# A change to a kernel

A Trainium2 kernel in Tile. Each change is traced through the code before it is run; then its result is given, and at the end why.

## The inputs

From the reference program:

~~~python
kernel_name = 'mk_seq_postln_d1_jaxref_r4_fa05a4'
~~~

The reference program's inputs, by name, type and shape:

~~~text
L0_attn_x: float32 [8, 1024, 256]
L0_attn_Wq: float32 [256, 256]
L0_attn_bq: float32 [256]
L0_attn_Wk: float32 [256, 256]
L0_attn_bk: float32 [256]
L0_attn_Wv: float32 [256, 256]
L0_attn_bv: float32 [256]
L0_attn_Wo: float32 [256, 256]
L0_attn_bo: float32 [256]
L0_ffn_router_w0: float32 [256, 32]
L0_ffn_wg0: float32 [32, 256, 128]
L0_ffn_wu0: float32 [32, 256, 128]
L0_ffn_wd0: float32 [32, 128, 256]
L0_ffn_router_w1: float32 [256, 32]
L0_ffn_wg1: float32 [32, 256, 128]
L0_ffn_wu1: float32 [32, 256, 128]
L0_ffn_wd1: float32 [32, 128, 256]
~~~

## The kernel

This version passes the check below. Parts that the changes do not touch are left out, as marked.

~~~python
from collections import defaultdict
from contextlib import ExitStack, nullcontext
import numpy as np
import concourse.bass as bass
import concourse.tile as tile
from concourse import mybir
from concourse.bass import ds, ts
from concourse.masks import make_identity
from concourse._compat import with_exitstack
F32 = mybir.dt.float32
F32R = mybir.dt.float32r
BF16 = mybir.dt.bfloat16
I32 = mybir.dt.int32
U32 = mybir.dt.uint32
AF = mybir.ActivationFunctionType
ALU = mybir.AluOpType
AX = mybir.AxisListType
P = 128
B, L, D = 8, 1024, 256
H, DH = 16, 16
E, HID, TOPK = 32, 128, 2
NG = H // 4
NTB = L // P
NT = B * NTB
NV = B * 2 * NG
CAP = B * L
BLK = 128
NBLK = B * L * TOPK // BLK + E
LEVELS = (2, 4, 6, 7, 8)
DONE = {b: (b * L * TOPK + E * (BLK - 1)) // BLK for b in LEVELS}
EARLY = ((B - 1) * L * TOPK - E * (BLK - 1)) // BLK
RUN = NBLK - E // 2
NOWHERE = 1 << 22
EPS = 1e-5
SPB = 2 * NG * NTB
NS = B * SPB
LEAD = 5
FIRST = 3
DMA = 4
MAX, TABLES, TAIL, MAKE, SCATTER, PARTS = range(6)
RATES = {"pe": (0.28, 0.7), "dve": (0.14, 0.8), "act": (0.2, 0.8), "pool": (1.25, 1.5)}
LAST_RATES = {**RATES, "dve": (0.28, 0.8)}
END_RATES = {"pe": (0.4, 0.7), "dve": (1.0, 1.0), "act": (0.3, 0.8), "pool": (1.25, 1.5)}
BLOCK_RATES = {"pe": (0.35, 0.7), "dve": (0.42, 0.8), "act": (0.4, 0.8), "pool": (0.31, 1.1)}
PINNED = True
KQ = 96
QPARTS = (0, 1, 2, 0, 1, 0)
KPARTS = (0, 0, 0, 1, 1, 2)
def bc(ap, axis, n):
    ap = ap.unsqueeze(axis)
    shape = list(ap.shape)
    shape[axis] = n
    return ap.to_broadcast(shape)
@with_exitstack
def postln_attn_moe_kernel(ctx: ExitStack, tc: tile.TileContext, x, xt, w, small, bo, wgu0, wd0, wgu1, wd1,
                           rope, out):
    nc = tc.nc
    PSUM = bass.MemoryType.PSUM
    const = ctx.enter_context(tc.tile_pool(name="const", bufs=1))
    dram = ctx.enter_context(tc.tile_pool(name="dram", bufs=1, space=bass.MemoryType.DRAM))
    xs = [dram.tile([E * CAP, D], F32, name=f"xs{g}") for g in range(2)]
    md = [dram.tile([E * CAP, 2], F32, name=f"md{g}") for g in range(2)]
    yk = [dram.tile([2 * B * L + NBLK * BLK, D], F32, name=f"yk{g}") for g in range(2)]
    yd = dram.tile([B * L, D], F32, name="yd")
    qd = [dram.tile([H, 2, 6, DH // 2, L], BF16, name=f"qd{i}") for i in range(2)]
    kd = [dram.tile([H, 2, 6, DH // 2, L], BF16, name=f"kd{i}") for i in range(2)]
    avd = [dram.tile([H, 32, L], F32, name=f"avd{i}") for i in range(2)]
    rzd = [dram.tile([P, 64], F32, name=f"rzd{i}") for i in range(2)]
    xv = x.rearrange("b l d -> (b l) d").rearrange("(t p) d -> p t d", p=P)
    ydv = yd.rearrange("(t p) d -> p t d", p=P)
    order = tc.keep_in_program_order
    def load(dst, src):
        return order(nc.sync.dma_start(dst, src))
    class InOrder:
        pinned = False
        def __init__(self, engine):
            self.engine, self.last = engine, {}
        def __getattr__(self, name):
            f = getattr(self.engine, name)
            def traced(*a, **k):
                i = f(*a, **k)
                self.last.pop("other", None)
                self.last["other"] = i.ins
                return order(i) if InOrder.pinned else i
            return traced
    pe, act, dve, gps = (InOrder(e) for e in (nc.tensor, nc.scalar, nc.vector, nc.gpsimd))
    def scatter_rows(kind, out, rows, src):
        last = [i for k, i in gps.last.items() if k != kind]
        with tc.issue_after(last[-1]) if last else nullcontext():
            ins = nc.gpsimd.indirect_dma_start(out=out[:, :], out_offset=bass.IndirectOffsetOnAxis(ap=rows, axis=0),
                                               in_=src, in_offset=None).ins
        gps.last.pop(kind, None)
        gps.last[kind] = ins
        return ins
    ident = const.tile([P, P], F32, name="ident")
    make_identity(nc, ident)
    epsc = const.tile([P, 1], F32, name="epsc")
    nc.vector.memset(epsc, EPS)
    iota_e = const.tile([P, E], F32, name="iota_e")
    nc.gpsimd.iota(iota_e, pattern=[[1, E]], base=0, channel_multiplier=0,
                   allow_small_or_imprecise_dtypes=True)
    iota_p = const.tile([P, 1], F32, name="iota_p")
    nc.gpsimd.iota(iota_p, pattern=[[1, 1]], base=0, channel_multiplier=1,
                   allow_small_or_imprecise_dtypes=True)
    count = const.tile([P, 2 * E], F32, name="count")
    nc.vector.memset(count, 0.0)
    make, attn, after, rest, final = (ExitStack() for _ in range(5))
    def pool(stack, name, bufs, side="left", **kw):
        return stack.enter_context(tc.tile_pool(name=name, bufs=bufs, side=side, **kw))
    t2, t4 = pool(rest, "t2", 3, "right"), pool(rest, "t4", 4, "right")
    t1, w4 = pool(after, "t1", 1, "right"), pool(after, "w4", 4, "right")
    a1, a2, a3 = (pool(attn, f"a{i}", i, "right") for i in (1, 2, 3))
    qs, ks, vt, free = [None] * 3, [None] * 3, [None] * 2, {}
    def ring(stack, i):
        r = pool(stack, f"ring{i}", 1, "right")
        qs[i] = r.tile([KQ + 3, 4, 512], BF16, name=f"qs{i}")
        ks[i] = r.tile([KQ + 3, 2, 4, 512], BF16, name=f"ks{i}")
    def values_of(stack, i):
        vt[i] = pool(stack, f"vt{i}", 1, "right").tile([P, NTB, H, DH + 1], F32, name=f"vt{i}")
# ... lines 120 to 123 left out
        free[step] = ExitStack()
        what(free[step], i)
    wpool = pool(make, "wpool", 1)
    cs = wpool.tile([P, 2, L], F32, name="cs")
    wqT, wkT = ([wpool.tile([P, 2, 2, P], F32R, name=f"w{n}T{i}") for i in range(2)] for n in "qk")
    wvT = [wpool.tile([P, 2, D], F32R, name=f"wvT{i}") for i in range(2)]
    bqc = wpool.tile([P, 2], F32, name="bqc")
    bkc = wpool.tile([P, 2], F32, name="bkc")
    zero = wpool.tile([P, D], F32, name="zero")
    nowhere = wpool.tile([P, E, 2], F32, name="nowhere")
    identb = a1.tile([P, P], BF16, name="identb")
    nc.vector.tensor_copy(identb, ident)
    woT = [t1.tile([P, 2, D], F32R, name=f"woT{i}") for i in range(2)]
    wr = t1.tile([P, 2, 2 * E], F32, name="wr")
    bob = t1.tile([P, D], F32, name="bob")
    iota_k = t1.tile([P, 2], F32, name="iota_k")
    nc.gpsimd.iota(iota_k, pattern=[[1, 2]], base=0, channel_multiplier=0,
                   allow_small_or_imprecise_dtypes=True)
    onesb = t1.tile([P, P], BF16, name="onesb")
    nc.vector.memset(onesb, 1.0)
    before = t1.tile([P, P], BF16, name="before")
# ... lines 145 to 147 left out
    iota_t = t1.tile([P, NT], F32, name="iota_t")
# ... lines 149 to 156 left out
    def ps2(name):
        return p2.tile([P, 2, 512], F32, tag="p2", name=name)
    def bank(name, dt=F32):
        return p1.tile([P, 512], dt, tag="p1", name=name)
    xin = {}
    def load_x(b, half):
        xin[b, half] = w4k.tile([P, 2, 512], F32, tag="xin", name=f"xin{b}_{half}")
        load(xin[b, half], xt[b, half])
    def split(hi, lo, src):
        nc.scalar.copy(hi, src)
        nc.vector.tensor_tensor(lo, src, hi, ALU.subtract)
    av = pa.tile([P, 512], F32, name="av")
    nc.vector.memset(av, 0.0)
    with tc.tile_pool(name="wload", bufs=1) as wl:
        wn = wl.tile([P, 4, 2, D], F32, name="wn")
# ... lines 172 to 174 left out
        sm = wl.tile([P, 6], F32, name="sm")
# ... lines 176 to 178 left out
        bo1 = wl.tile([P, D], F32, name="bo1")
# ... lines 180 to 185 left out
        for n, dst in enumerate((wkT, wqT, wvT, woT)):
            split(*(t if n >= 2 else t.rearrange("p c a m -> p c (a m)") for t in dst), wn[:, n])
        bvr = wl.tile([P, 2, P], F32, name="bvr")
# ... lines 189 to 191 left out
        ps = ps2("psbo")
# ... lines 193 to 203 left out
    def zeros(g, q):
        def first(a):
            return a.rearrange("(e n) d -> n e d", e=E)[0:P]
        load(first(xs[g])[:, ts(q, 8), :], bc(zero, 1, 8))
        if q == 0:
            load(first(md[g]), nowhere)
    xT, raw, pt = {}, {}, {}
    def products(out, lhs, rhs, part):
        steps = [(i, j, c) for i, j in ((0, 0), (0, 1), (1, 0)) for c in range(2)]
        for n, (i, j, c) in enumerate(steps):
            if n % part == 0:
                yield int(n > 0), dict(pe=0.64)
            pe.matmul(out, lhs(i, c), rhs(j, c), start=n == 0, stop=n == len(steps) - 1)
    def split_x(b, half, eng):
        x = xin.pop((b, half))
        hi, lo = xT[b, half] = [xp.tile([P, 2, 512], F32R, tag=f"xT{i}", name=f"xT{b}_{half}_{i}") for i in range(2)]
        for c in range(2):
            yield 1, dict(act=0.5)
            act.copy(hi[:, c, :], x[:, c, :])
        for c in range(2):
            yield 1, dict(pool=1.2)
            eng.tensor_tensor(lo[:, c, :], x[:, c, :], hi[:, c, :], ALU.subtract)
    def project_qk(b, op, half):
        r = raw[b, op, half] = rp.tile([P, 2, 512], F32, tag="raw", name=f"raw{b}_{op}_{half}")
        x = xT[b, half]
        w, bias = ((wqT, bqc), (wkT, bkc))[op]
        for a in range(2):
            yield 1, dict(bank=1)
            ps = bank(f"psqk{b}_{op}_{half}_{a}")
            yield from products(ps, lambda i, c: w[i][:, c, a, :], lambda j, c: x[j][:, c, :], 3)
            yield 0, dict(act=0.57, bank=-1)
            act.activation(r[:, a, :], ps, AF.Identity, bias=bias[:, a : a + 1])
    def project_v(b, half):
        x = xT[b, half]
        for t in (0, 2):
            yield 1, dict(bank=1)
            ps = bank(f"psv{b}_{half}_{t}").rearrange("p (t d) -> p t d", t=2)
            for k in range(2):
                yield k, {}
                yield from products(ps[:, k, :], lambda i, c: x[i][:, c, ts(t + k, P)], lambda j, c: wvT[j][:, c, :], 6)
            yield 0, dict(act=0.48, bank=-1)
            act.copy(vt[b % 2][:, ds(half * 4 + t, 2), :, 0:DH], ps.rearrange("p t (h i) -> p t h i", h=H))
    def rotate(b, op, half, eng):
        r = raw.pop((b, op, half))
        t = w4k.tile([P, 2, 512], F32, tag="rt", name=f"rt{b}_{op}_{half}")
        h, m, l = pt[b, op, half] = [ptp.tile([P, 2, 512], BF16, tag="pt", name=f"pt{b}_{op}_{half}_{i}")
                                     for i in range(3)]
        cos, sin = (cs[:, i, ts(half, 512)] for i in range(2))
        for dst, by in ((t, sin), (r, cos)):
# ... lines 253 to 259 left out
        for dst, a, b in ((m, r, h), (r, r, h), (l, r, m)):
            yield 0, dict(pool=2.1)
            eng.tensor_tensor(dst, a, b, ALU.subtract)
    def store_parts(b, op, half, heads=range(H)):
        src = pt[b, op, half]
        dst, parts = ((qd, QPARTS), (kd, KPARTS))[op]
        rows = ds(heads.start * 8, len(heads) * 8)
        for i in sorted(range(6), key=lambda i: parts[i]):
            load(dst[b % 2][heads.start : heads.stop, half, i], src[parts[i]][rows].rearrange("p a t -> p (a t)"))
    def unit(v):
        b, i = divmod(v, 2 * NG)
        return b, *divmod(i, NG)
    def load_stack(v, op):
        b, half, g = unit(v)
        src, dst = ((qd, qs[v % 3]), (kd, ks[v % 3]))[op]
        for i in range(2) if op else (half,):
            load(dst[0:KQ, i] if op else dst[0:KQ],
                 src[b % 2][ts(g, 4), i].rearrange("h b i (a t) -> (b i a) h t", a=2))
    negm = {}
    def max_tile(m):
        v, k = divmod(m, 2 * NTB)
        t, j = divmod(k, 4)
        if k == 0:
            negm[v] = a2.tile([P, 4, NTB // 2], F32, tag="negm", name=f"negm{v}")
        ps = ps2(f"psm{v}_{k}")
        for c in range(2):
            pe.matmul(ps[:, c, :], qs[v % 3][0:KQ, j, ts(t, P)],
                      ks[v % 3][0:KQ, c, j, :], start=True, stop=True)
        dve.tensor_reduce(negm[v][:, j, t : t + 1], ps.rearrange("p a n -> p (a n)"), AX.X,
                          ALU.max, negate=True)
    def finish_max(v):
        yield 0, {}
        n = negm.pop(v)
        p = a2.tile([P, 3, 4, NTB // 2], BF16, tag="negp", name=f"negp{v}")
# ... lines 294 to 301 left out
        ps = bank(f"psn{v}", BF16)[0:48, 0:P]
        pe.transpose(ps, p.rearrange("p s j t -> p (s j t)"), identb)
        yield 0, dict(act=0.16, bank=-1)
        nm = a2.tile([48, P], BF16, tag="nm", name=f"nm{v}")
# ... lines 306 to 308 left out
    def score(v, c, j, wide):
        if j == 0:
            es[v, c] = a3.tile([P, 4, 512], F32, tag="es", name=f"es{v}_{c}")
        if wide and j % 2:
            return
        n = 2 if wide else 1
        name = f"pss{v}_{c}_{j}"
        ps = ps2(name) if wide else bank(name).rearrange("p (n q) -> p n q", n=1)
        for i in range(n):
            pe.matmul(ps[:, i, :], ks[v % 3][:, c // 4, j + i, ts(c % 4, P)], qs[v % 3][:, j + i, :], start=True, stop=True)
        act.activation(es[v, c][:, j : j + n, :], ps, AF.Exp, scale=DH ** -0.5)
    def values(v, c):
        b, half, g = unit(v)
        e = es.pop((v, c))
        for j in range(4):
            pe.matmul(av[ds(32 * j, DH + 1), :], vt[b % 2][:, c, 4 * g + j, :], e[:, j, :],
                      start=(c == 0), stop=(c == NTB - 1))
    def keep_values(v, c):
        b, half, g = unit(v)
        if c == NTB - 1:
            ev = a2.tile([P, 512], F32, tag="ev", name=f"ev{v}")
            act.copy(ev, av)
            left["act"] = min(left["act"] - 0.48, 0)
            load(avd[b % 2][ts(g, 4), :, ts(half, 512)], ev)
# ... lines 333 to 337 left out
        eng.tensor_single_scalar(t.bitcast(I32), v.bitcast(I32), 1, op=ALU.logical_shift_right)
# ... lines 339 to 350 left out
    NH = NTB // 2
    S = 2 * NH
    def tail(b, half):
        nm = f"{b}_{half}"
        tiles = ds(b * NTB + half * NH, NH)
        def small(pool, shape, tag, dt=F32):
            return pool.tile(shape, dt, tag=tag, name=f"{tag}{nm}")
        side, on = (gps, "pool") if b < B - 1 else (dve, "dve")
        def cost(us):
            return {on: us * (2 if on == "pool" else 1)}
        copy, cp = (act.copy, "act") if b < B - 1 else (dve.tensor_copy, "dve")
        yield 0, {}
        src = avd[b % 2][:, :, ts(half, 512)]
# ... lines 364 to 368 left out
        last = (b, half) == (B - 1, 1)
        keep = pool(final, "t2b", 1) if last else t2
        rows = small(keep, [P, NH, D], "rows")
# ... lines 372 to 391 left out
        st = small(t1, [P, NH, 6], "bst")
# ... lines 393 to 478 left out
        ps = bank(f"psk{nm}")
# ... lines 480 to 498 left out
        if last:
            flow(SCATTER, 2 * (NS + 1 + EARLY), scatter(b, rows, mt, spos, (1,)))
    def scatter(b, rows, mt, spos, groups):
        yield 1, {}
        for g in groups:
            for dst, name in ((xs, "rows"), (md, "meta")):
                for t in range(NH):
                    for k in range(2):
                        yield (t == 0 and k == 0), dict(pool=1.04)
                        i = (t * 2 + g) * 2 + k
                        sca = scatter_rows("rows", dst[g], spos[:, i : i + 1],
                                           rows[:, t, :] if dst is xs else mt[:, t, g, k, :])
                        tc.declare_no_dep(sca, group=f"{name}{g}", reason="each row has a slot of its own")
                        tc.add_to_no_dep_group(f"{name}{g}", sca)
                        if b == B - 1 and g == 0:
                            tc.declare_no_dep(sca, group="early", reason="these blocks were full before")
                            tc.add_to_no_dep_group("late", sca)
    E2 = 2 * E
    upto, same = (t1.tile([E2, E2], F32, name=n) for n in ("upto", "same"))
    grp = t1.tile([E2, 2, P], F32, name="grp")
    iota_b, ind, pos = (t1.tile([E2, NBLK], F32, name=n) for n in ("iota_b", "ind", "pos"))
    base_e, up = (t1.tile([E2, 1], F32, name=n) for n in ("base_e", "up"))
    nc.gpsimd.memset(upto, 1.0)
    nc.gpsimd.affine_select(out=upto, in_=upto, compare_op=ALU.is_ge, fill=0.0, base=0,
                            pattern=[[1, E2]], channel_multiplier=-1)
    nc.gpsimd.memset(upto[0:E, E:E2], 0.0)
    nc.gpsimd.memset(grp, 0.0)
    nc.gpsimd.memset(same, 0.0)
    for g in range(2):
        nc.gpsimd.memset(grp[ts(g, E), g, :], 1.0)
        nc.gpsimd.memset(same[ts(g, E), ts(g, E)], 1.0)
    nc.gpsimd.iota(iota_b, pattern=[[1, NBLK]], base=0, channel_multiplier=0,
                   allow_small_or_imprecise_dtypes=True)
    nc.gpsimd.iota(base_e, pattern=[[1, 1]], base=0, channel_multiplier=CAP,
                   allow_small_or_imprecise_dtypes=True)
    nc.vector.tensor_scalar_add(base_e[E:E2], base_e[E:E2], float(-E * CAP))
    nc.vector.memset(up[0:E], 0.0)
    nc.vector.memset(up[E:E2], float(BLK - 1))
    table, used = {}, []
    def numbers(nm, what, src, n, row, dst):
        yield 1, dict(pe=0.5, bank=1)
        ps = bank(f"pst{nm}{what}")[:, 0 : 2 * NBLK].rearrange("p (g n) -> p g n", g=2)
        for g in range(len(dst)):
            pe.matmul(ps[:, g, 0:n], grp[:, g, :], src[:, 0:n], start=True, stop=True)
        yield 0, dict(dve=0.5, bank=-1)
        for g, (d, i) in enumerate(dst):
            dve.tensor_scalar(d, ps[row, g, i:n], *{"e": (1.0 / CAP, 0.0), "r": (1.0, 0.0), "o": (1.0, float(BLK))}[what],
                              op0=ALU.mult, op1=ALU.add)
    def tables(level):
        last = level == len(LEVELS) - 1
        cols = t1.tile([E2, 8], F32, tag="cols", name=f"cols{level}")
        cnt, nb, ends, first, off, lim = (cols[:, i : i + 1] for i in range(6))
        nbi = t1.tile([E2, 1], I32, tag="nbi", name=f"nbi{level}")
        upto_now = t1.tile([E2, 1], F32, tag=f"used{level % 2}", name=f"used{level}")
        t, i, p = (t1.tile([E2, NBLK], F32, tag=f"r{i}", name=f"r{level}_{i}") for i in range(3))
        if level == 0:
            i, p = ind, pos
        yield 0, dict(dve=0.5)
        dve.tensor_tensor(t[:, 0:E2], count[0:E2], ident[0:E2, 0:E2], ALU.mult)
        dve.tensor_reduce(cnt, t[:, 0:E2], AX.X, ALU.add)
        yield 0, dict(dve=0.4)
        if last:
            dve.tensor_scalar_add(nbi, cnt, float(BLK - 1))
        else:
            dve.tensor_tensor(nbi, cnt, up, ALU.add)
        dve.tensor_single_scalar(nbi, nbi, BLK.bit_length() - 1, op=ALU.logical_shift_right)
        yield 0, dict(dve=0.3)
        dve.tensor_copy(upto_now, nbi)
        if used:
            dve.tensor_tensor(nb, upto_now, used[-1], ALU.subtract)
        yield 1, dict(pe=0.1, bank=1)
        ps = bank(f"pse{level}")[0:E2, 0:1]
        pe.matmul(ps, upto, nb if used else upto_now, start=True, stop=not used)
        if used:
            pe.matmul(ps, same, used[-1], start=False, stop=True)
        yield 0, dict(dve=0.4, bank=-1)
        dve.tensor_copy(ends, ps)
# ... lines 576 to 578 left out
        yield 0, dict(dve=0.6)
        dve.tensor_scalar(t, iota_b, ends, None, op0=ALU.is_ge)
        dve.tensor_scalar(p, iota_b, off if used else first, float(BLK), op0=ALU.subtract, op1=ALU.mult)
        yield 0, dict(dve=0.6)
# ... lines 583 to 595 left out
        if last:
# ... lines 597 to 604 left out
            dve.tensor_tensor(t, i, t, ALU.add)
            def places(tab, row):
                return [(tab[row, EARLY:NBLK], EARLY), (tab[row, NBLK : 2 * NBLK], 0)]
            for what, src, tab, row in (("e", i, table["br"], slice(0, 1)), ("r", t, table["br"], slice(32, 33)),
# ... lines 609 to 611 left out
            dve.tensor_copy(table["run"], table["o"][0:1, RUN : 2 * NBLK : NBLK])
    todo = defaultdict(list)
    def at(step, task):
        todo[step].append(task)
    flows, now = [], [-1 << 20]
    left = defaultdict(float, bank=1)
    def flow(priority, slot, gen):
        f = [priority, slot, {}, gen]
        flows.append(f)
        flows.sort(key=lambda f: f[0])
        advance(f, max(slot, now[0]))
    def advance(f, slot):
        try:
            gap, f[2] = next(f[3])
            f[1] = slot + gap
        except StopIteration:
            flows[:] = [i for i in flows if i is not f]
    def run(slot, rates):
        now[0] = slot
        for e, (rate, most) in rates.items():
            left[e] = min(left[e] + rate, most)
        while True:
            for f in list(flows):
                need = f[2]
                if need.get("bank", 0) > 0 and f[0] > MAX and flows[0][0] == MAX:
                    continue
                if f[1] <= slot and all(left[e] > 0 for e, t in need.items() if t > 0 and (f[0] > MAX or e == "bank")):
                    for e, t in need.items():
                        left[e] -= t
                    for e in ("dve", "act"):
                        left[e] += need.get("pe", 0)
                    advance(f, slot)
                    break
            else:
                return
    def make_parts(b, op, half):
        yield from rotate(b, op, half, gps)
        yield DMA // 2, {}
        store_parts(b, op, half)
        if (b, op, half) == (B - 1, 0, 1):
            make.close()
    def make_qkv(b):
        for half in range(2):
            yield from split_x(b, half, gps)
            yield 2, {}
        for op, half in ((1, 0), (1, 1), (0, 0), (0, 1)):
            yield from project_qk(b, op, half)
            flow(PARTS, 0, make_parts(b, op, half))
            if op == 0:
                yield from project_v(b, half)
# ... lines 662 to 677 left out
    def through(gen):
        for _ in gen:
            pass
# ... lines 681 to 696 left out
    for i in range(8):
        g, q = divmod(i, 4)
        at(8 * i, lambda g=g, q=q: zeros(g, q))
    weights = ((wgu0, wd0), (wgu1, wd1))
    wts = [[None, None], [None, None]]
    def open_weights(stack, g, i, side):
        shape, n = (([P, E, 2, 2, HID], 2), ([P, E, D], 4))[i]
        t = wts[g][i] = pool(stack, f"we{g}_{i}", 1, side).tile(shape, F32, name=f"we{g}_{i}")
        if i == 0:
            t = t.rearrange("p e i j f -> p e (i j f)")
        return [lambda q=q: load(t[:, ts(q, n)], weights[g][i][:, ts(q, n)]) for q in range(E // n)]
    mp, ex = {}, [ExitStack() for _ in range(2)]
    def open_tables():
        kp = pool(ctx, "kp", 1)
        table["far"] = kp.tile([P, 1], F32, name="far")
        nc.gpsimd.memset(table["far"], float(NOWHERE))
        table["br"] = kp.tile([33, 2 * NBLK], I32, name="br")
        table["run"] = kp.tile([1, 2], I32, name="run")
        table["o"] = kp.tile([P, 2 * NBLK], BF16, name="tab")
    def open_experts():
        for n in (2, 3, 4, 9):
            mp[n] = pool(ctx, f"m{n}", n)
        for i, part in enumerate(open_weights(ex[0], 0, 0, "left")):
            at(NS - 2 * SPB // NG + 2 + i, part)
    def open_down():
        for i, part in enumerate(open_weights(ex[0], 0, 1, "left")):
            at(NS - NTB + 2 + i // 2, part)
    at(SPB * (B - 1) + 1, open_tables)
    at(NS - 2 * SPB // NG + 1, open_experts)
    at(NS - NTB + 1, open_down)
    def tasks(step):
        for task in todo.pop(step, []):
            task()
    for step in sorted(todo):
        if step < -NTB - LEAD:
            tasks(step)
    for step in range(-NTB - LEAD, NS + 1):
        m = 2 * (step + NTB + LEAD)
        more = m < 2 * NTB * NV
        v, c = divmod(step, NTB)
        live = 0 <= step < NS
        InOrder.pinned = PINNED
        rates = END_RATES if not more else RATES if step < SPB * (B - 1) else LAST_RATES
        tasks(step)
        if live:
            assert c or v not in negm
            score(v, c, 0, not more)
        if more:
            max_tile(m)
        if live:
            score(v, c, 1, not more)
        if step >= 1:
            values(*divmod(step - 1, NTB))
        run(2 * step, rates)
        if live:
            score(v, c, 2, not more)
        if more:
            max_tile(m + 1)
        if step >= 1:
            keep_values(*divmod(step - 1, NTB))
        if live:
            score(v, c, 3, not more)
        run(2 * step + 1, rates)
    InOrder.pinned = False
    attn.close()
    st, expert, row0 = {}, {}, {}
    xload = []
    AHEAD = 4
    m2, m3, m4, m9 = (mp[n] for n in (2, 3, 4, 9))
    def registers(engine, row, g, n, top, into, after):
        with tc.issue_after(after) if after is not None else nullcontext():
            _, v = nc.values_load_multi_w_load_instructions(
                table["br"][row : row + 1, ds(g * NBLK + n, AHEAD)], engines=[engine], min_val=0, max_val=top,
                skip_runtime_bounds_check_because="the table holds no others")
        for i in range(AHEAD):
            into[g, n + i] = v[i]
    def fetch(g, n):
        if n % AHEAD == 0:
            registers(mybir.EngineType.SP, 32, g, n, E * CAP - BLK, row0, xload[-1] if xload and n != RUN else None)
        r0 = row0.pop((g, n))
        xb = m4.tile([P, D], F32, tag="xb", name=f"xb{g}_{n}")
        mb = m9.tile([P, 2], F32, tag="mb", name=f"mb{g}_{n}")
        for dst, src in ((xb, xs), (mb, md)):
            ld = load(dst, src[g][ds(r0, BLK), :])
            if g == 0 and n < EARLY:
                tc.declare_no_dep(ld.ins, group="late", reason="these blocks were full before")
                tc.add_to_no_dep_group("early", ld.ins)
        xload.append(ld.ins)
        st[g, n] = [xb, mb]
    def turn(g, n):
        xb, mb = st[g, n]
        ps = banks("px", f"px{g}_{n}")[:, 0 : 2 * BLK].rearrange("p (j n) -> p j n", j=2)
        for j in range(2):
            order(nc.tensor.transpose(ps[:, j, :], xb[:, j:D:2], ident))
        xbT = m2.tile([P, 2, BLK], F32, tag="xbT", name=f"xbT{g}_{n}")
        order(nc.vector.tensor_copy(xbT, ps))
        i = g * NBLK + n
        to = m9.tile([P, 1], I32, tag="to", name=f"to{g}_{n}")
        if g == 0 and n < EARLY:
            order(nc.vector.tensor_copy(to, mb[:, 0:1]))
        else:
            a = m2.tile([P, 1], F32, tag="a", name=f"a{g}_{n}")
            order(nc.vector.scalar_tensor_tensor(a, iota_p, table["o"][:, i : i + 1], table["far"],
                                                 op0=ALU.is_lt, op1=ALU.mult))
            order(nc.vector.tensor_tensor(a, a, mb[:, 0:1], ALU.add))
            order(nc.vector.scalar_tensor_tensor(to, iota_p, float(2 * B * L + n * BLK), a, op0=ALU.add, op1=ALU.min))
        st[g, n] = [xbT, mb, to]
    def up(g, n):
        xbT = st[g, n][0]
        wgu = wts[g][0]
        if n in (0, RUN):
            registers(mybir.EngineType.PE, 0, g, n, E - 1, expert, None)
        e = expert[g, n]
        pgu = banks("pg", f"pgu{g}_{n}")
        for j in range(2):
            mm = order(nc.tensor.matmul(pgu[:, 0 : 2 * HID], xbT[:, j, :],
                                        wgu[:, ds(e, 1), :, j, :].rearrange("p e i f -> p (e i) f"),
                                        start=(j == 0), stop=(j == 1)))
        if n % AHEAD == AHEAD - 1 and n + 1 not in (RUN, NBLK):
            registers(mybir.EngineType.PE, 0, g, n + 1, E - 1, expert, mm.ins)
        h = m2.tile([P, HID], F32, tag="h", name=f"h{g}_{n}")
        order(nc.scalar.activation(h, pgu[:, 0:HID], AF.Silu))
        order(nc.vector.tensor_tensor(h, h, pgu[:, HID : 2 * HID], ALU.mult))
        st[g, n].append(h)
    def turn_h(g, n):
        h = st[g, n][3]
        ps = banks("ph", f"ph{g}_{n}")[:, 0:BLK]
        order(nc.tensor.transpose(ps, h, ident))
        hT = m2.tile([P, BLK], F32, tag="hT", name=f"hT{g}_{n}")
        order(nc.scalar.copy(hT, ps))
        st[g, n].append(hT)
    def down(g, n):
        _, mb, to, _, hT = st.pop((g, n))
        e = expert.pop((g, n))
        pyt = banks("py", f"py{g}_{n}")[:, 0:D]
        order(nc.tensor.matmul(pyt, hT, wts[g][1][:, ds(e, 1), :].rearrange("p e f -> p (e f)"), start=True,
                               stop=True))
        yb = m3.tile([P, D], F32, tag="yb", name=f"yb{g}_{n}")
        order(nc.scalar.activation(yb, pyt, AF.Copy, scale=mb[:, 1:2]))
        sca = scatter_rows("results", yk[g], to[:, 0:1], yb)
        tc.declare_no_dep(sca, group=f"yk{g}", reason="each row has a slot of its own")
        tc.add_to_no_dep_group(f"yk{g}", sca)
        for b in LEVELS[:-1] if g else ():
            if n >= DONE[b]:
                tc.declare_no_dep(sca, group=f"read{b}", reason="these tokens' rows are all of the blocks before")
                tc.add_to_no_dep_group(f"behind{b}", sca)
    BEFORE = 16
    def behind_run(g):
        return nc.values_load(table["run"][:, g : g + 1], min_val=0, max_val=BLK,
                              skip_runtime_bounds_check_because="a number of a block's rows")
    def group(g, between):
        def blocks(start, stop, between=lambda n: None):
            for n in range(start, stop + 7):
                for lag, stage in ((0, fetch), (5, up), (3, turn), (6, turn_h), (7, down)):
                    if start <= n - lag < stop:
                        stage(g, n - lag)
                between(n)
        more = []
        def also(n):
            if n == RUN - BEFORE:
                more.append(behind_run(g))
            between(n)
        blocks(0, RUN, also)
        with tc.If(more[0] < BLK):
            gps.last.clear()
            blocks(RUN, NBLK)
        gps.last.clear()
        xload.clear()
    one, own = ExitStack(), {}
    ring5 = pool(one, "ring", 5, space=PSUM)
    def banks(tag, name):
        if own:
            return own[tag].tile([P, 512], F32, tag=tag, name=name)
        return ring5.tile([P, 512], F32, tag="ring", name=name)
    parts = []
    def between(n):
        tasks(NS + 1 + n)
        for k in range(2):
            run(2 * (NS + n + 1) + k, BLOCK_RATES)
        if n == EARLY - 2:
            while len(flows) > 1:
                run(now[0] + 1, BLOCK_RATES)
        if n == EARLY:
            one.close()
            after.close()
            rest.close()
            for tag in ("px", "pg", "ph", "py"):
                own[tag] = pool(ctx, tag, 2, space=PSUM)
            parts.extend(open_weights(ex[1], 1, 0, "right"))
        if n > EARLY and not flows and wts[1][1] is None:
            final.close()
            parts.extend(open_weights(ex[1], 1, 1, "right"))
        if parts and n % 2:
            parts.pop(0)()
    group(0, between)
    ex[0].close()
    fp = ctx.enter_context(tc.tile_pool(name="fp", bufs=1))
    f3 = ctx.enter_context(tc.tile_pool(name="f3", bufs=6))
    f4 = ctx.enter_context(tc.tile_pool(name="f4", bufs=4))
    acc = fp.tile([P, NT, D], F32, name="acc")
    ov = out.rearrange("b l d -> (b l) d").rearrange("(t p) d -> p t d", p=P)
    CT = 2
    NF = NT // CT
    EVERY = 2.7
    LATE = NF // 2
    part = {}
    def rows_in(g, i, pool):
        if g == 0:
            load(acc[:, ts(i, CT), :], ydv[:, ts(i, CT), :])
        r = part[g, i] = pool.tile([P, CT, 2, D], F32, tag="r", name=f"r{g}_{i}")
        ld = load(r.rearrange("p t k d -> p t (k d)"),
                  yk[g][0 : 2 * B * L].rearrange("(t p k) d -> p t (k d)", p=P, k=2)[:, ts(i, CT), :])
        b = next(b for b in LEVELS if i * CT < b * NTB)
        if g and b < B:
            tc.declare_no_dep(ld.ins, group=f"behind{b}", reason="these tokens' rows are all of the blocks before")
            tc.add_to_no_dep_group(f"read{b}", ld.ins)
    def group_rows(i):
        return acc[:, ts(i, CT), :]
    def finish(i0, n):
        t0 = i0 * CT
        n *= CT
        mv = f4.tile([P, n, 2], F32, tag="mv", name=f"mvf{i0}")
        st = f4.tile([P, n, 6], F32, tag="bst", name=f"bstf{i0}")
# ... lines 920 to 925 left out
        v, r, t, nb = (f4.tile([P, n], F32, tag=f"is{k}", name=f"isf{i0}_{k}") for k in range(4))
# ... lines 927 to 932 left out
    def store(i):
        yield 0, {}
        load(ov[:, ts(i, CT), :], group_rows(i))
    S1 = now[0] + 16
    def pair(g, i, eng):
        r = part[g, i]
        paired.append((g, i))
        yield 0, dict(dve=0.6) if eng is dve else dict(pool=1.2)
        eng.tensor_tensor(r[:, :, 0, :], r[:, :, 0, :], r[:, :, 1, :], ALU.add)
    def add(g, i):
        yield 0, dict(dve=0.6)
        rows = group_rows(i)
        dve.tensor_tensor(rows, rows, part.pop((g, i))[:, :, 0, :], ALU.add)
        if g and i < LATE and i % 4 == 3:
            flow(TAIL, 0, finish(i - 3, 4))
# ... lines 948 to 952 left out
    behind = [(g, i) for n, g, i in seq if n > RUN + 5]
    paired = []
    def combine():
        for k, (n, g, i) in enumerate(seq):
            if (g, i) in behind:
                return
            yield max(0, S1 + n - now[0]), {}
            rows_in(g, i, f3)
            if k >= 2:
                yield from pair(*seq[k - 2][1:], gps)
            if k >= 3:
                yield from add(*seq[k - 3][1:])
    GROUP_RATES = {"dve": (0.75, 1.0), "act": (0.8, 1.0), "pool": (0.6, 1.3)}
    flow(MAKE, S1, combine())
    InOrder.pinned = True
    def between(n):
        run(S1 + n, GROUP_RATES)
    group(1, between)
    ex[1].close()
    fr = ctx.enter_context(tc.tile_pool(name="fr", bufs=NF - LATE))
    for g, i in behind:
        rows_in(g, i, fr)
    late = {}
    def moments(i):
        rows = group_rows(i)
        mv = late[i] = fr.tile([P, CT, 2], F32, tag="mv", name=f"mvl{i}")
        st = fr.tile([P, CT, 6], F32, tag="bst", name=f"bstl{i}")
        for j in range(CT):
            dve.bn_stats(st[:, j, :], rows[:, j, :])
        for j in range(CT):
            dve.bn_aggr(mv[:, j, :], st[:, j, :])
        act.activation(mv[:, :, 1], mv[:, :, 1], AF.Sqrt, bias=epsc)
    def norm(i):
        rows, mv = group_rows(i), late.pop(i)
        nb = fr.tile([P, CT], F32, tag="nb", name=f"nbl{i}")
        dve.reciprocal(mv[:, :, 1], mv[:, :, 1])
        dve.scalar_tensor_tensor(nb, mv[:, :, 0], -1.0, mv[:, :, 1], op0=ALU.mult, op1=ALU.mult)
        for j in range(CT):
            act.activation(rows[:, j, :], rows[:, j, :], AF.Identity, bias=nb[:, j : j + 1], scale=mv[:, j, 1:2])
# ... lines 992 to 1004 left out
def rope_table():
    inv = np.float32(1.0) / np.float32(10000.0) ** (np.arange(0, DH, 2, dtype=np.float32) / np.float32(DH))
    freqs = np.outer(inv, np.arange(L, dtype=np.float32))
    rows = np.stack([np.cos(freqs), np.sin(freqs)], axis=1).astype(np.float32)
    return np.ascontiguousarray(np.tile(rows, (H, 1, 1)))
def kernel_arrays(inputs):
    def a(name):
        return np.asarray(inputs["L0_" + name])
    def columns(v):
        return v.reshape(H, 2, DH // 2).transpose(0, 2, 1).reshape(P, 2)
# ... lines 1015 to 1033 left out
def kernel(**inputs):
    import concourse.bacc as _bacc
    from concourse.bass_utils import run_bass_kernel_spmd as _run
    nc = _bacc.Bacc("TRN2", target_bir_lowering=False, num_devices=1)
    arrays = kernel_arrays(inputs)
    args = [nc.dram_tensor(name, a.shape, mybir.dt.from_np(a.dtype), kind="ExternalInput").ap()
            for name, a in arrays.items()]
    args.append(nc.dram_tensor("out_0_dram", (B, L, D), F32, kind="ExternalOutput").ap())
    with tile.TileContext(nc) as tc:
        postln_attn_moe_kernel(tc, *args)
    r = _run(nc, [arrays], core_ids=[0])
    return r.results[0]["out_0_dram"]
~~~

## The check

Each version is built for the chip and then run in the instruction-level simulator with its race detector on. The run must end, and the outputs must be finite and agree with the reference within bounds. A version can fail by a data race, a semaphore race, a deadlock, NaN or inf, wrong values, a read of memory that it has not written, or a refusal by the build. The simulator fills memory that was never written with NaN and refuses most reads of bytes that still belong to an earlier tile. Tile gives a tile its slot at its first write; tiles of one tag take their slots in the order in which the code first writes them, while other ready work may be reordered; a deadlock over slots is found when the kernel is built.

## Change 1, to the kernel above

~~~diff
--- before.py
+++ after.py
@@ -517,7 +517,7 @@
     upto, same = (t1.tile([E2, E2], F32, name=n) for n in ("upto", "same"))
     grp = t1.tile([E2, 2, P], F32, name="grp")
     iota_b, ind, pos = (t1.tile([E2, NBLK], F32, name=n) for n in ("iota_b", "ind", "pos"))
-    base_e, up = (t1.tile([E2, 1], F32, name=n) for n in ("base_e", "up"))
+    base_e, round_up = (t1.tile([E2, 1], F32, name=n) for n in ("base_e", "round_up"))
     nc.gpsimd.memset(upto, 1.0)
     nc.gpsimd.affine_select(out=upto, in_=upto, compare_op=ALU.is_ge, fill=0.0, base=0,
                             pattern=[[1, E2]], channel_multiplier=-1)
@@ -532,8 +532,8 @@
     nc.gpsimd.iota(base_e, pattern=[[1, 1]], base=0, channel_multiplier=CAP,
                    allow_small_or_imprecise_dtypes=True)
     nc.vector.tensor_scalar_add(base_e[E:E2], base_e[E:E2], float(-E * CAP))
-    nc.vector.memset(up[0:E], 0.0)
-    nc.vector.memset(up[E:E2], float(BLK - 1))
+    nc.vector.memset(round_up[0:E], 0.0)
+    nc.vector.memset(round_up[E:E2], float(BLK - 1))
     table, used = {}, []
     def numbers(nm, what, src, n, row, dst):
         yield 1, dict(pe=0.5, bank=1)
@@ -560,7 +560,7 @@
         if last:
             dve.tensor_scalar_add(nbi, cnt, float(BLK - 1))
         else:
-            dve.tensor_tensor(nbi, cnt, up, ALU.add)
+            dve.tensor_tensor(nbi, cnt, round_up, ALU.add)
         dve.tensor_single_scalar(nbi, nbi, BLK.bit_length() - 1, op=ALU.logical_shift_right)
         yield 0, dict(dve=0.3)
         dve.tensor_copy(upto_now, nbi)
@@ -706,6 +706,113 @@
             t = t.rearrange("p e i j f -> p e (i j f)")
         return [lambda q=q: load(t[:, ts(q, n)], weights[g][i][:, ts(q, n)]) for q in range(E // n)]
     mp, ex = {}, [ExitStack() for _ in range(2)]
+    st, expert, row0 = {}, {}, {}
+    xload = []
+    AHEAD = 4
+    def registers(engine, row, g, n, top, into, after):
+        with tc.issue_after(after) if after is not None else nullcontext():
+            _, v = nc.values_load_multi_w_load_instructions(
+                table["br"][row : row + 1, ds(g * NBLK + n, AHEAD)], engines=[engine], min_val=0, max_val=top,
+                skip_runtime_bounds_check_because="the table holds no others")
+        for i in range(AHEAD):
+            into[g, n + i] = v[i]
+    def fetch(g, n):
+        if (g, n) in st:
+            return
+        if n % AHEAD == 0:
+            registers(mybir.EngineType.SP, 32, g, n, E * CAP - BLK, row0, xload[-1] if xload and n != RUN else None)
+        r0 = row0.pop((g, n))
+        xb = mp[5].tile([P, D], F32, tag="xb", name=f"xb{g}_{n}")
+        mb = mp[9].tile([P, 2], F32, tag="mb", name=f"mb{g}_{n}")
+        for dst, src in ((xb, xs), (mb, md)):
+            ld = load(dst, src[g][ds(r0, BLK), :])
+            if g == 0 and n < EARLY:
+                tc.declare_no_dep(ld.ins, group="late", reason="these blocks were full before")
+                tc.add_to_no_dep_group("early", ld.ins)
+        xload.append(ld.ins)
+        st[g, n] = [xb, mb]
+    def turn(g, n):
+        xb, mb = st[g, n]
+        ps = banks("px", f"px{g}_{n}")[:, 0 : 2 * BLK].rearrange("p (j n) -> p j n", j=2)
+        for j in range(2):
+            order(nc.tensor.transpose(ps[:, j, :], xb[:, j:D:2], ident))
+        xbT = mp[2].tile([P, 2, BLK], F32, tag="xbT", name=f"xbT{g}_{n}")
+        order(nc.vector.tensor_copy(xbT, ps))
+        i = g * NBLK + n
+        to = mp[9].tile([P, 1], I32, tag="to", name=f"to{g}_{n}")
+        if g == 0 and n < EARLY:
+            order(nc.vector.tensor_copy(to, mb[:, 0:1]))
+        else:
+            a = mp[2].tile([P, 1], F32, tag="a", name=f"a{g}_{n}")
+            order(nc.vector.scalar_tensor_tensor(a, iota_p, table["o"][:, i : i + 1], table["far"],
+                                                 op0=ALU.is_lt, op1=ALU.mult))
+            order(nc.vector.tensor_tensor(a, a, mb[:, 0:1], ALU.add))
+            order(nc.vector.scalar_tensor_tensor(to, iota_p, float(2 * B * L + n * BLK), a, op0=ALU.add, op1=ALU.min))
+        st[g, n] = [xbT, mb, to]
+    def up(g, n):
+        xbT = st[g, n][0]
+        wgu = wts[g][0]
+        if n in (0, RUN):
+            registers(mybir.EngineType.PE, 0, g, n, E - 1, expert, None)
+        e = expert[g, n]
+        pgu = banks("pg", f"pgu{g}_{n}")
+        for j in range(2):
+            mm = order(nc.tensor.matmul(pgu[:, 0 : 2 * HID], xbT[:, j, :],
+                                        wgu[:, ds(e, 1), :, j, :].rearrange("p e i f -> p (e i) f"),
+                                        start=(j == 0), stop=(j == 1)))
+        if n % AHEAD == AHEAD - 1 and n + 1 not in (RUN, NBLK):
+            registers(mybir.EngineType.PE, 0, g, n + 1, E - 1, expert, mm.ins)
+        h = mp[2].tile([P, HID], F32, tag="h", name=f"h{g}_{n}")
+        order(nc.scalar.activation(h, pgu[:, 0:HID], AF.Silu))
+        order(nc.vector.tensor_tensor(h, h, pgu[:, HID : 2 * HID], ALU.mult))
+        st[g, n].append(h)
+    def turn_h(g, n):
+        h = st[g, n][3]
+        ps = banks("ph", f"ph{g}_{n}")[:, 0:BLK]
+        order(nc.tensor.transpose(ps, h, ident))
+        hT = mp[2].tile([P, BLK], F32, tag="hT", name=f"hT{g}_{n}")
+        order(nc.scalar.copy(hT, ps))
+        st[g, n].append(hT)
+    def down(g, n):
+        _, mb, to, _, hT = st.pop((g, n))
+        e = expert.pop((g, n))
+        pyt = banks("py", f"py{g}_{n}")[:, 0:D]
+        order(nc.tensor.matmul(pyt, hT, wts[g][1][:, ds(e, 1), :].rearrange("p e f -> p (e f)"), start=True,
+                               stop=True))
+        yb = mp[3].tile([P, D], F32, tag="yb", name=f"yb{g}_{n}")
+        order(nc.scalar.activation(yb, pyt, AF.Copy, scale=mb[:, 1:2]))
+        sca = scatter_rows("results", yk[g], to[:, 0:1], yb)
+        tc.declare_no_dep(sca, group=f"yk{g}", reason="each row has a slot of its own")
+        tc.add_to_no_dep_group(f"yk{g}", sca)
+        for b in LEVELS[:-1] if g else ():
+            if n >= DONE[b]:
+                tc.declare_no_dep(sca, group=f"read{b}", reason="these tokens' rows are all of the blocks before")
+                tc.add_to_no_dep_group(f"behind{b}", sca)
+    BEFORE = 16
+    def behind_run(g):
+        return nc.values_load(table["run"][:, g : g + 1], min_val=0, max_val=BLK,
+                              skip_runtime_bounds_check_because="a number of a block's rows")
+    def group(g, between):
+        def blocks(start, stop, between=lambda n: None):
+            for n in range(start, stop + 7):
+                for lag, stage in ((0, fetch), (5, up), (3, turn), (6, turn_h), (7, down)):
+                    if start <= n - lag < stop:
+                        stage(g, n - lag)
+                between(n)
+        more = []
+        def also(n):
+            if n == RUN - BEFORE:
+                more.append(behind_run(g))
+            between(n)
+        blocks(0, RUN, also)
+        for n in range(AHEAD - 2 if g == 0 else 0):
+            fetch(1, n)
+        with tc.If(more[0] < BLK):
+            gps.last.clear()
+            blocks(RUN, NBLK)
+        gps.last.clear()
+        if g:
+            xload.clear()
     def open_tables():
         kp = pool(ctx, "kp", 1)
         table["far"] = kp.tile([P, 1], F32, name="far")
@@ -714,7 +821,7 @@
         table["run"] = kp.tile([1, 2], I32, name="run")
         table["o"] = kp.tile([P, 2 * NBLK], BF16, name="tab")
     def open_experts():
-        for n in (2, 3, 4, 9):
+        for n in (2, 3, 5, 9):
             mp[n] = pool(ctx, f"m{n}", n)
         for i, part in enumerate(open_weights(ex[0], 0, 0, "left")):
             at(NS - 2 * SPB // NG + 2 + i, part)
@@ -724,6 +831,7 @@
     at(SPB * (B - 1) + 1, open_tables)
     at(NS - 2 * SPB // NG + 1, open_experts)
     at(NS - NTB + 1, open_down)
+    at(NS - 2, lambda: [fetch(0, n) for n in range(3)])
     def tasks(step):
         for task in todo.pop(step, []):
             task()
@@ -759,109 +867,6 @@
         run(2 * step + 1, rates)
     InOrder.pinned = False
     attn.close()
-    st, expert, row0 = {}, {}, {}
-    xload = []
-    AHEAD = 4
-    m2, m3, m4, m9 = (mp[n] for n in (2, 3, 4, 9))
-    def registers(engine, row, g, n, top, into, after):
-        with tc.issue_after(after) if after is not None else nullcontext():
-            _, v = nc.values_load_multi_w_load_instructions(
-                table["br"][row : row + 1, ds(g * NBLK + n, AHEAD)], engines=[engine], min_val=0, max_val=top,
-                skip_runtime_bounds_check_because="the table holds no others")
-        for i in range(AHEAD):
-            into[g, n + i] = v[i]
-    def fetch(g, n):
-        if n % AHEAD == 0:
-            registers(mybir.EngineType.SP, 32, g, n, E * CAP - BLK, row0, xload[-1] if xload and n != RUN else None)
-        r0 = row0.pop((g, n))
-        xb = m4.tile([P, D], F32, tag="xb", name=f"xb{g}_{n}")
-        mb = m9.tile([P, 2], F32, tag="mb", name=f"mb{g}_{n}")
-        for dst, src in ((xb, xs), (mb, md)):
-            ld = load(dst, src[g][ds(r0, BLK), :])
-            if g == 0 and n < EARLY:
-                tc.declare_no_dep(ld.ins, group="late", reason="these blocks were full before")
-                tc.add_to_no_dep_group("early", ld.ins)
-        xload.append(ld.ins)
-        st[g, n] = [xb, mb]
-    def turn(g, n):
-        xb, mb = st[g, n]
-        ps = banks("px", f"px{g}_{n}")[:, 0 : 2 * BLK].rearrange("p (j n) -> p j n", j=2)
-        for j in range(2):
-            order(nc.tensor.transpose(ps[:, j, :], xb[:, j:D:2], ident))
-        xbT = m2.tile([P, 2, BLK], F32, tag="xbT", name=f"xbT{g}_{n}")
-        order(nc.vector.tensor_copy(xbT, ps))
-        i = g * NBLK + n
-        to = m9.tile([P, 1], I32, tag="to", name=f"to{g}_{n}")
-        if g == 0 and n < EARLY:
-            order(nc.vector.tensor_copy(to, mb[:, 0:1]))
-        else:
-            a = m2.tile([P, 1], F32, tag="a", name=f"a{g}_{n}")
-            order(nc.vector.scalar_tensor_tensor(a, iota_p, table["o"][:, i : i + 1], table["far"],
-                                                 op0=ALU.is_lt, op1=ALU.mult))
-            order(nc.vector.tensor_tensor(a, a, mb[:, 0:1], ALU.add))
-            order(nc.vector.scalar_tensor_tensor(to, iota_p, float(2 * B * L + n * BLK), a, op0=ALU.add, op1=ALU.min))
-        st[g, n] = [xbT, mb, to]
-    def up(g, n):
-        xbT = st[g, n][0]
-        wgu = wts[g][0]
-        if n in (0, RUN):
-            registers(mybir.EngineType.PE, 0, g, n, E - 1, expert, None)
-        e = expert[g, n]
-        pgu = banks("pg", f"pgu{g}_{n}")
-        for j in range(2):
-            mm = order(nc.tensor.matmul(pgu[:, 0 : 2 * HID], xbT[:, j, :],
-                                        wgu[:, ds(e, 1), :, j, :].rearrange("p e i f -> p (e i) f"),
-                                        start=(j == 0), stop=(j == 1)))
-        if n % AHEAD == AHEAD - 1 and n + 1 not in (RUN, NBLK):
-            registers(mybir.EngineType.PE, 0, g, n + 1, E - 1, expert, mm.ins)
-        h = m2.tile([P, HID], F32, tag="h", name=f"h{g}_{n}")
-        order(nc.scalar.activation(h, pgu[:, 0:HID], AF.Silu))
-        order(nc.vector.tensor_tensor(h, h, pgu[:, HID : 2 * HID], ALU.mult))
-        st[g, n].append(h)
-    def turn_h(g, n):
-        h = st[g, n][3]
-        ps = banks("ph", f"ph{g}_{n}")[:, 0:BLK]
-        order(nc.tensor.transpose(ps, h, ident))
-        hT = m2.tile([P, BLK], F32, tag="hT", name=f"hT{g}_{n}")
-        order(nc.scalar.copy(hT, ps))
-        st[g, n].append(hT)
-    def down(g, n):
-        _, mb, to, _, hT = st.pop((g, n))
-        e = expert.pop((g, n))
-        pyt = banks("py", f"py{g}_{n}")[:, 0:D]
-        order(nc.tensor.matmul(pyt, hT, wts[g][1][:, ds(e, 1), :].rearrange("p e f -> p (e f)"), start=True,
-                               stop=True))
-        yb = m3.tile([P, D], F32, tag="yb", name=f"yb{g}_{n}")
-        order(nc.scalar.activation(yb, pyt, AF.Copy, scale=mb[:, 1:2]))
-        sca = scatter_rows("results", yk[g], to[:, 0:1], yb)
-        tc.declare_no_dep(sca, group=f"yk{g}", reason="each row has a slot of its own")
-        tc.add_to_no_dep_group(f"yk{g}", sca)
-        for b in LEVELS[:-1] if g else ():
-            if n >= DONE[b]:
-                tc.declare_no_dep(sca, group=f"read{b}", reason="these tokens' rows are all of the blocks before")
-                tc.add_to_no_dep_group(f"behind{b}", sca)
-    BEFORE = 16
-    def behind_run(g):
-        return nc.values_load(table["run"][:, g : g + 1], min_val=0, max_val=BLK,
-                              skip_runtime_bounds_check_because="a number of a block's rows")
-    def group(g, between):
-        def blocks(start, stop, between=lambda n: None):
-            for n in range(start, stop + 7):
-                for lag, stage in ((0, fetch), (5, up), (3, turn), (6, turn_h), (7, down)):
-                    if start <= n - lag < stop:
-                        stage(g, n - lag)
-                between(n)
-        more = []
-        def also(n):
-            if n == RUN - BEFORE:
-                more.append(behind_run(g))
-            between(n)
-        blocks(0, RUN, also)
-        with tc.If(more[0] < BLK):
-            gps.last.clear()
-            blocks(RUN, NBLK)
-        gps.last.clear()
-        xload.clear()
     one, own = ExitStack(), {}
     ring5 = pool(one, "ring", 5, space=PSUM)
     def banks(tag, name):
~~~

### Trace

**Step 1, the hunks in order.**
- 1 to 3: the SBUF tile `up` ([64,1], pool t1) becomes `round_up` in its allocation, its two memsets and the `tensor_tensor` in `tables`.
- 4: `st`, `expert`, `row0`, `xload`, `AHEAD`, `registers`, `fetch`, `turn`, `up`, `turn_h`, `down`, `BEFORE`, `behind_run` and `group` move ahead of the step loop. `m2`, `m3`, `m4`, `m9` become `mp[2]`, `mp[3]`, `mp[5]`, `mp[9]`. `fetch` returns early when `(g, n) in st`. `group(0)` calls `fetch(1, n)` for n = 0, 1 before `tc.If`. `xload.clear()` runs only after group 1.
- 5: `open_experts` opens sizes (2, 3, 5, 9), so tag `xb` has 5 slots.
- 6: `at(NS - 2, ...)` fetches (0,0), (0,1), (0,2).
- 7: the old definitions are removed.

**Step 2, the rename.** `tables` is a closure that runs during the step loop. With `def up` now executed first, the old name would have given it a function. All printed uses of the tile now read `round_up`: allocation, both memsets (rows 0:32 and 32:64) and the add. Lines 576 to 604 of `tables` are partly left out, so no other use can be seen. In the printed lines the name is whole.

**Step 3, names at the early call.** Constants: SPB = 64, NS = 512, NBLK = 160, RUN = 144, EARLY = (14336 - 4064)//128 = 80. `open_tables` runs at step 449, `open_experts` at 512 - 32 + 1 = 481, and the new task at 510. So `table["br"]`, `mp[5]` and `mp[9]` exist by then. `fetch` uses no `banks`; `turn` and the later stages do, and they run only from `group`, after `banks` is defined. No name is missing.

**Step 4, does the early read meet unwritten table entries?** `fetch(0, 0)` loads `br[32:33, 0:4]` into SP registers. The last level writes `tab[row, EARLY:NBLK]` and the group 1 half, so entries 0 to 79 must come from an earlier level, by the bound after batch 6 (`LEVELS` entry 7). The writer is in the left-out lines, and so is its start slot. What is printed: `TABLES` is priority 1, batch 6 ends its attention at step 448, and there are about 60 steps left, with a pool budget of 1.25 per half-step. Two halves of batch 6 need 2*32 scatters at 1.04, about 67 units, against about 150. The previous code made the same read at about step 513. The move is three steps; there is apparent room, but the exact slot cannot be closed from print.

**Step 5, the row data of blocks 0 to 2.** Scatters from batches 0 to 6 traced before the load give ordinary write-then-read dependencies. Batch 7's g == 0 scatters declare no dependency with "early", and the loads do so with "late". Does tracing the loads before more of those scatters break anything? The declarations are made on both sides, and blocks below 80 were full before batch 7, so the rows are disjoint. Half 1 of batch 7 could already be interleaved with group 0's fetches before the change. That exemption keeps its meaning.

**Step 6, SP order.** The three fetches now sit on SP ahead of the `avd` stores and weight loads of the last steps. They wait for scatters of batch 6, whose sources were computed earlier; those scatters need no later SP load. This costs time, not a cycle, provided Step 4's tracing order holds.

**Step 7, group 0's first trips.** n = 0, 1, 2: `(0, n) in st`, return. n = 3: `row0.pop((0, 3))` was filled by the n = 0 register load. n = 4: registers, issued after `xload[-1]`, the (0,3) load. `down` pops `st` only after a block's fetch turn has passed, so no block is fetched twice.

**Step 8, the prefetch of group 1.** It follows `blocks(0, RUN, also)`, whose last n is 150. Are all xs[1] scatters traced? At n = 78 the loop drains flows to one; the remaining flow may be the final group 1 scatter, 16 copies for xs and md together from slot 2*593. Two runs a block at 0.31 finish it in about 27 blocks, before 150. The loads then depend on those writes, since no exemption is declared for g = 1. The g = 1 table half was written by the last level, ahead of that drain.

**Step 9, slots across the If.** (1,0) and (1,1) hold two xb and two mb tiles until group 1, after the If. Inside it xb has 5 - 2 = 3 slots. Fetch n is written before `turn(n - 3)`, so four are live in code order. Does it lock? The load of n waits on SP for the transposes of n - 3, and those wait only for the load of n - 3; PE's order up, turn, turn_h, down never needs fetch n. For mb, 9 - 2 = 7: fetch n waits for `down(n - 7)`, which likewise needs nothing from fetch n. Slots come from a free pool, so the held slots need not be taken in rotation. In group 1 the two tiles are consumed normally. The wait graph has no loop.

**Step 10, registers over the If.** `row0[1,0..3]` is loaded on SP before the branch; entries 2 and 3 are used afterwards, on either path. The load is outside the If, so it happens whichever path is taken. Two values stay live across. n = RUN takes `after=None`. `xload` keeps entries from inside the If, but (1,2) and (1,3) are appended before n = 4 reads `xload[-1]`, so no edge to an instruction inside the branch arises.

**Step 11, space.** One more xb is 1024 bytes. The tight printed moment is all four weight tiles: 2*(65536 + 32768) = 196608. const: 512 + 32 + 128 + 32 + 256 = 960. kp: 32 + 1280 + 32 + 640 = 1984. m2: 2*(1024 + 32 + 512 + 512) = 4160. m3: 3072. m5: 5120. m9: 9*64 = 576. The total is 212480; 208 KiB is 212992, the usable figure the Trainium skill's SBUF page gives as approximate. At most 512 bytes remain, if no left-out line adds to `const`. At steps 481 to 511 the right-hand pools are partly left out, so that sum cannot be formed.

**Step 12, weighing.** No certain fault was met. Slots, names, dependencies and registers close. The riskiest new access is the step-510 read of `br[32, 0:4]` with the rows it addresses; the printed priorities and budgets favour its writers being traced first. Behind it stands the margin of at most 512 bytes, which a refused build would expose. The forecast is that the version passes.

Verdict before the run: it passes the check (chance of passing: 77 in 100).

### Result

The version deadlocked.

~~~text
DeadlockException: Deadlock detected!
Tile xb0_144_25172 (needed by I-25162, BassTileConditionalBlock from kernel.py::810) is waiting for a slot of tag 'xb' of pool 'm5' (bufs=5); only 2 of that tag's slots are held (by xb1_0_25154, xb1_1_25158), but this control-flow block can't start until as many are free as its body uses.
If the tiles on a line above must be live at the same time, raise bufs= for their tag or give some of them another tag.
  line 1047, in kernel: with tile.TileContext(nc) as tc:
~~~

## Trying a fix

The conditional block starts only when `xb` has as many free slots as its body uses; `xb1_0` and `xb1_1` hold 2 of 5. The body calls `fetch` for n before `turn` for n - 3, so four `xb` tiles are live in code order, and three are free. The holders are released by group 1's `turn`, after the block: a cycle set off by `fetch(1, n)` before `tc.If`. `mb` has the same slip: fetch n to `down` n - 7 makes eight live, against 9 - 2 = 7 free. The repair must keep prefetched tiles out of the body's tags. Two separate `xb` tiles beside the body's four need 1024 bytes more, above the 512 that step 11 leaves, so one block is prefetched into a pool of its own.

~~~diff
--- before.py
+++ after.py
@@ -723,6 +723,7 @@
             registers(mybir.EngineType.SP, 32, g, n, E * CAP - BLK, row0, xload[-1] if xload and n != RUN else None)
         r0 = row0.pop((g, n))
-        xb = mp[5].tile([P, D], F32, tag="xb", name=f"xb{g}_{n}")
-        mb = mp[9].tile([P, 2], F32, tag="mb", name=f"mb{g}_{n}")
+        held = (g, n) == (1, 0)
+        xb = mp[1 if held else 4].tile([P, D], F32, tag="xb", name=f"xb{g}_{n}")
+        mb = mp[1 if held else 9].tile([P, 2], F32, tag="mb", name=f"mb{g}_{n}")
         for dst, src in ((xb, xs), (mb, md)):
             ld = load(dst, src[g][ds(r0, BLK), :])
@@ -806,5 +807,5 @@
             between(n)
         blocks(0, RUN, also)
-        for n in range(AHEAD - 2 if g == 0 else 0):
+        for n in range(AHEAD - 3 if g == 0 else 0):
             fetch(1, n)
         with tc.If(more[0] < BLK):
@@ -822,5 +823,5 @@
         table["o"] = kp.tile([P, 2 * NBLK], BF16, name="tab")
     def open_experts():
-        for n in (2, 3, 5, 9):
+        for n in (1, 2, 3, 4, 9):
             mp[n] = pool(ctx, f"m{n}", n)
         for i, part in enumerate(open_weights(ex[0], 0, 0, "left")):
~~~

At the branch the body's pools again have all 4 `xb` and 9 `mb` slots, as in the passing kernel, while block (1, 0) waits in pool `m1`. Five `xb` tiles remain in all; the extra `mb` slot costs 32 bytes, leaving 480 by the trace's sum. Registers for (1, 1) to (1, 3) still cross the branch. The unseen table-writing order at step 510 and left-out space could hide a second fault, but a pass is likely. Chance of passing: 80 in 100.

The patched version passed the check.

The run confirms that keeping the held tiles out of the body's pools clears the deadlock, though the patched version was not run on a chip. It cures the fault and gives up the early fetch of block (1, 1). Untested: one held block in the pools of change 1 would leave four `xb` and eight `mb` slots, enough only if the body uses no more than its code order keeps live; the message does not print that number. The pass shows no hidden second fault; the `mb` shortage was not tested alone.

## Why change 1 failed

The deciding rule is in the message: a conditional block starts only when a tag whose tiles in the body are all first written there, as those of `xb` are here, has as many free slots as its whole body uses. The body is scheduled as one unit, so it cannot wait part-way for a slot held by work behind it. Before the change, block 143 was turned at n = 146 of `blocks(0, RUN, also)`, so no `xb` was held across the If.

On a chip. The build stops while the instructions are being ordered, so no program exists and nothing reaches a chip.

The trace in hindsight. Step 9 went wrong. It had the right counts, "5 - 2 = 3 slots" and "four are live in code order", but closed with "The wait graph has no loop". It assumed that fetches inside the If could wait one by one for earlier transposes of the same body. That holds for a straight run of instructions, not for `with tc.If(...)`, which needs its slots at the start. Its remark that the two tiles "are consumed normally" in group 1 names the far end of the cycle without seeing it.

The same step passed `mb` with seven free slots without counting what the body keeps live. Step 12's "Slots, names, dependencies and registers close" falls with it, as far as the slots go.

Step 6 also slipped, without effect here: the printed weight loads of group 0 are traced at steps 482 to 497 and 506 to 509, so the fetches at step 510 come after them on SP, not ahead of them.

To carry over. When a change writes a pooled tile before a `tc.If`, does not use it in the If body and still needs it after, subtract the held slots from `bufs` and compare the rest with the slots that the whole If body uses, at least as many as it keeps live in code order, for every tag the body shares; the body cannot recycle its way past a shortage at its start.
